# A change to a kernel

A Trainium2 kernel in raw Bass. Each change is traced through the code before it is run; then its result is given, and at the end why.

## The inputs

From the reference program:

~~~python
kernel_name = 'mk_seq_postln_d1_jaxref_r8_22b9d2'
_drawn_inputs = setup_inputs
def setup_inputs(seed: int=0):
    np.random.seed(seed)
    _w = jnp.asarray
    def _L0_attn_setup():
        import jax, jax.numpy as jnp
        import numpy as np
        B, S, E, H = (8, 128, 128, 16)
        EPS = 0.001
        key = jax.random.key(seed)
        ks = jax.random.split(key, 5)
        x = jax.random.normal(ks[0], (B, S, E), dtype=jnp.float32)
        Wq = jax.random.normal(ks[1], (E, E), dtype=jnp.float32) * 0.02
        Wk = jax.random.normal(ks[2], (E, E), dtype=jnp.float32) * 0.02
        Wv = jax.random.normal(ks[3], (E, E), dtype=jnp.float32) * 0.02
        rel_table = jax.random.normal(ks[4], (2 * S - 1, H), dtype=jnp.float32) * 0.02
        gamma = jnp.ones((E,), dtype=jnp.float32)
        beta = jnp.zeros((E,), dtype=jnp.float32)
        return {'x': x, 'Wq': Wq, 'Wk': Wk, 'Wv': Wv, 'rel_table': rel_table, 'gamma': gamma, 'beta': beta}
    _L0_attn_in = _L0_attn_setup()
    def _L0_ffn_setup():
        import jax, jax.numpy as jnp
        import numpy as np
        TOP_K = 4
        key = jax.random.key(seed)
        ks = jax.random.split(key, 5)
        B, T, D = (2, 128, 128)
        P, PD = (32, 32)
        return {'x': jax.random.normal(ks[0], (B, T, D), dtype=jnp.float32), 'hasher_w': jax.random.normal(ks[1], (PD, D), dtype=jnp.float32) * 0.03, 'keys': jax.random.normal(ks[2], (P, PD), dtype=jnp.float32) * 0.1, 'values_down': jax.random.normal(ks[3], (P, D, PD), dtype=jnp.float32) * 0.01, 'values_up': jax.random.normal(ks[4], (P, PD, D), dtype=jnp.float32) * 0.01, 'scale': jnp.full((1,), 0.1, dtype=jnp.float32)}
    _L0_ffn_in = _L0_ffn_setup()
    _d = {'L0_attn_x': _L0_attn_in['x'], 'L0_attn_Wq': _L0_attn_in['Wq'], 'L0_attn_Wk': _L0_attn_in['Wk'], 'L0_attn_Wv': _L0_attn_in['Wv'], 'L0_attn_rel_table': _L0_attn_in['rel_table'], 'L0_attn_gamma': _L0_attn_in['gamma'], 'L0_attn_beta': _L0_attn_in['beta'], 'L0_ffn_hasher_w': _L0_ffn_in['hasher_w'], 'L0_ffn_keys': _L0_ffn_in['keys'], 'L0_ffn_values_down': _L0_ffn_in['values_down'], 'L0_ffn_values_up': _L0_ffn_in['values_up'], 'L0_ffn_scale': _L0_ffn_in['scale']}
    _x0 = _d['L0_attn_x']
    _d['L0_attn_x'] = jax.random.normal(jax.random.fold_in(jax.random.key(seed), 1), (4, 512, 128), dtype=_x0.dtype)
    del _x0
    return _d
def setup_inputs(seed=0):
    import zlib
    import numpy as np
    out = dict(_drawn_inputs(seed))
    spreads = {'L0_attn_gamma': (1.0, 0.2), 'L0_attn_beta': (0.0, 0.1)}
    factors = {'L0_attn_Wq': 8.0,
     'L0_attn_Wk': 8.0,
     'L0_ffn_hasher_w': 42.005,
     'L0_ffn_keys': 41.407,
     'L0_ffn_values_down': 44.173,
     'L0_ffn_values_up': 40.714}
    for name, (base, spread) in spreads.items():
        noise = np.random.default_rng([zlib.crc32(name.encode()), seed]).standard_normal(out[name].shape)
        drawn = base * np.exp(spread * noise) if base else spread * noise
        out[name] = jnp.asarray(drawn.astype(out[name].dtype))
    for name, factor in factors.items():
        out[name] = (out[name] * factor).astype(out[name].dtype)
    return out
~~~

## The kernel

This version passes the check below. Parts that the changes do not touch are left out, as marked.

~~~python
import concourse.bass as bass
from concourse import mybir
from contextlib import ExitStack
def bass_postln_attention_product_key_ffn(nc, x, w_q, w_k, w_v, rel_table, gamma, beta,
                                          hasher_w, keys, values_down, values_up, ffn_scale, out):
    F32, BF16 = mybir.dt.float32, mybir.dt.bfloat16
    ALU, ACT, AX = mybir.AluOpType, mybir.ActivationFunctionType, mybir.AxisListType
    B, S, E = x.shape
    H = rel_table.shape[1]
    D = E // H
    P = 128
    C = S // P
    J = 4
    G = H // J
    U = G * C
    NE, PD = keys.shape
    NJ = P // PD
    FJ = NE // NJ
    PAIRS, HALF_TILE = G // 2, 16
    TOPK = 4
    PARTS = 3
    TERMS = PARTS * PARTS * D
    SHIFT_ROW = TERMS
    SCORE_SCALE = float(E) ** -0.5
    LEAD = 7
    EARLY = (LEAD - 1) * C
    HPB = S // H
    LAST = rel_table.shape[0] - 1
    NWIN = S
# ... lines 30 to 33 left out
    CG = sum(constant_from((g + 1) * J - 1) == 0 for g in range(G))
# ... lines 35 to 38 left out
    with ctx:
# ... lines 40 to 43 left out
        def sem(name):
            return ctx.enter_context(nc.semaphore(name))
        ident, ident_bf = sb("ident", [P, P]), sb("ident_bf", [P, P], BF16)
        minus_half, zeros = sb("minus_half", [P, C]), sb("zeros", [P, NE])
        wq_sb, wk_sb, wv_sb = sb("wq_sb", [P, E]), sb("wk_sb", [P, E]), sb("wv_sb", [P, E])
        gamma_sb, beta_sb = sb("gamma_sb", [P, E]), sb("beta_sb", [P, E])
        hasher_sb, keys_sb, keys_t = sb("hasher_sb", [PD, E]), sb("keys_sb", [NE, PD]), sb("keys_t", [PD, NE])
        sim_w = sb("sim_w", [P, NE])
# ... lines 52 to 55 left out
        rel_t = sb("rel_t", [P, NWIN])
        x_sb = sb("x_sb", [P, B, C, E])
        x_t = sb("x_t", [P, 2, S])
        parts = sb("parts", [P, B, 2, PARTS, S], BF16)
        resid = sb("resid", [P, 2, 2, S])
        v_all = sb("v_all", [P, C, H, B, D])
        v_cur = sb("v_cur", [P, C, H, TILE])
        q_stack, k_stack = sb("q_stack", [P, H, S], BF16), sb("k_stack", [P, H, S], BF16)
        neg_max = sb("neg_max", [P, 2, J * C])
        shift_parts = sb("shift_parts", [P, P // (J * C), J * C], BF16)
# ... lines 66 to 71 left out
        bias_t = sb("bias_t", [P, 2, S])
# ... lines 73 to 79 left out
        sim, top = sb("sim", [P, C, NE]), sb("top", [P, C, 8])
        sdiff, sexp = sb("sdiff", [P, C, NE]), sb("sexp", [P, C, NE])
        above, ties, rank = sb("above", [P, C, NE]), sb("ties", [P, C, NE]), sb("rank", [P, C, NE])
        keep, mask, wexp = sb("keep", [P, C, NE]), sb("mask", [P, C, NE]), sb("wexp", [P, C, NE])
        n_above, wsum, winv, wscale = sb("n_above", [P, C]), sb("wsum", [P, C]), sb("winv", [P, C]), sb("wscale", [P, C])
        w_tok, w_res = sb("w_tok", [P, C, NE]), sb("w_res", [P, C, NE])
        w_parts, w_t = sb("w_parts", [P, C, PARTS, NE], BF16), sb("w_t", [PARTS * NE, S], BF16)
        spread = sb("spread", [PARTS * NE, FJ, NJ, PD], BF16)
# ... lines 88 to 90 left out
        y, y_out = sb("y", [P, C, E]), sb("y_out", [P, C, E])
        st_ps = pb("st_ps", [P, 3, S])
        sm_ps = pb("sm_ps", [P, 2, S])
        ov_ps = pb("ov_ps", [P, S])
        mi_ps = pb("mi_ps", [P, S])
        si_ps = pb("si_ps", [P, S])
        stack_dram = nc.dram_tensor("stack_dram", [B, 2, H, D * PARTS * PARTS, S], BF16, kind="Internal").ap()
        rel_dram = nc.dram_tensor("rel_dram", [NWIN + P // H, H], F32, kind="Internal").ap()
        waits_met = sem("waits_met")
        consts_made, stack_set = sem("consts_made"), sem("stack_set")
        x_loaded = [sem(f"x_loaded{b}") for b in range(B)]
# ... lines 102 to 113 stand in the diff
            sem("bias_mm"), sem("bias_copied"), sem("bias_turned"), sem("bias_kept"))
        scores_ready, probs_ready, pv_done = sem("scores_ready"), sem("probs_ready"), sem("pv_done")
        sm_ready, max_ready = sem("sm_ready"), sem("max_ready")
        shift_chain, shift_split = sem("shift_chain"), sem("shift_split")
        v_ready, o_copied, rsum_ready = sem("v_ready"), sem("o_copied"), sem("rsum_ready")
        xb_ready = sem("xb_ready")
        misc_ready, misc_done, hidden_made = sem("misc_ready"), sem("misc_done"), sem("hidden_made")
        side_ready, side_done = sem("side_ready"), sem("side_done")
        dve_step, pool_step, act_step = sem("dve_step"), sem("pool_step"), sem("act_step")
        spread_made, w_split, w_chain = sem("spread_made"), sem("w_split"), sem("w_chain")
        tail_spread, tail_copied = sem("tail_spread"), sem("tail_copied")
        tail_made, late_step, late_pool = sem("tail_made"), sem("late_step"), sem("late_pool")
        weighed, tail_weighed = sem("weighed"), sem("tail_weighed")
        y_made, y_stored = sem("y_made"), sem("y_stored")
        def maxima_of(t, u, more):
            if t == 0 and u < C:
                return [divmod(k, C) for k in range(EARLY + u * (C + 1), EARLY + (u + 1) * (C + 1))]
            return [(u + LEAD, c) for c in range(C) if more or u + LEAD < U]
# ... lines 132 to 171 left out
        def down_bank(t, j):
            return st_ps[:, j % 3, :] if t == B else mi_ps[:, :]
        def tail_bank(j):
            return [ov_ps[:, :], sm_ps[:, 0, :], sm_ps[:, 1, :], mi_ps[:, :]][j % 4]
        def score_bank(k):
            return 1 if k == U * J - 1 else k % 3
        def scores_since(k):
            return next(n for n in range(1, 5) if score_bank((k - n) % (U * J)) == score_bank(k))
# ... lines 180 to 182 left out
        POOL_STEPS = ["bias", "aeps", "acentre", "apow", "ascale", "gamma", "resid", "beps", "bcentre", "bpow",
# ... lines 184 to 190 left out
        def pool_at(f, name):
            tail = f == B - 1
            if name in LATE_POOL:
                return f * len(LATE_POOL) + ((LATE_POOL_TAIL if tail else LATE_POOL).index(name) + 1)
# ... lines 195 to 204 stand in the diff
            return t == 0
        def apart(engine):
            engine.sem_inc(waits_met, 1)
        def rounds(engine, round_):
            for t, kind in enumerate(KINDS):
# ... lines 210 to 212 left out
        def _(sp):
            def load_slice(t, g):
                if not is0(t):
                    sp.wait_ge(scores_ready, (t - 1) * (J * U) + J * C * (g + 1))
                    apart(sp)
                for a, stack in enumerate((q_stack, k_stack)):
                    src = stack_dram[t, a, g * J:(g + 1) * J]
                    sp.dma_start(stack[0:TERMS, g * J:(g + 1) * J, :], src.rearrange("h r s -> r h s")) \
                      .then_inc(stack_loaded[g], 16)
            def load_shift(t, g):
                sp.wait_ge(misc_done, shift_job(t, g, is_kept))
                sp.dma_start(q_stack[SHIFT_ROW:SHIFT_ROW + PARTS, g * J:(g + 1) * J, :]
                             .rearrange("i h (c q) -> i (h c) q", c=C), shift_rows[:, :]).then_inc(shift_loaded[g], 16)
            sp.sem_inc(y_stored, 1)
            for b in range(B):
                sp.dma_start(x_sb[:, b], x[b].rearrange("(c p) e -> p c e", p=P)).then_inc(x_loaded[b], 16)
                if b == 0:
                    for dst, src in ((wq_sb, w_q), (wk_sb, w_k), (wv_sb, w_v)):
                        sp.dma_start(dst[:], src).then_inc(proj_loaded, 16)
            sp.dma_start(beta_sb[:], bass.AP(beta.tensor, 0, [[0, P], [1, E]])).then_inc(beta_loaded, 16)
            sp.dma_start(rel_dram[0:LAST + 1, :], rel_table).then_inc(rel_written, 16)
            sp.dma_start(rel_dram[LAST + 1:, :],
                         bass.AP(rel_table.tensor, LAST * H, [[0, NWIN + P // H - LAST - 1], [1, H]])).then_inc(rel_written, 16)
            sp.wait_ge(rel_written, 32)
            sp.dma_start(rel_win[:], bass.AP(rel_dram.tensor, 0, [[H, P], [H * P, NWIN // P], [1, P]])) \
              .then_inc(rel_loaded, 16)
            sp.dma_start(hasher_sb[:], hasher_w).then_inc(keys_loaded, 16)
            sp.dma_start(keys_sb[:], keys).then_inc(keys_loaded, 16)
            def write_parts(b, heads, written):
                for a in range(2):
                    sp.wait_ge(*((first_split, a + 1) if b == 0 else (low_made, split_count(b, a))))
                    rows = stack_dram[b, a, heads].rearrange("h (d i j) s -> (h d) i j s", i=PARTS, j=PARTS)
                    for n in range(PARTS):
                        dst = rows[:, :, n, :] if a == 0 else rows[:, n, :, :]
                        sp.dma_start(dst, parts[heads.start * D:heads.stop * D, b, a]).then_inc(written, 16)
# ... lines 248 to 254 stand in the diff
                load_slice(0, g)
            load_shift(0, 0)
            sp.dma_start(gamma_sb[:], bass.AP(gamma.tensor, 0, [[0, P], [1, E]])).then_inc(rows_loaded, 16)
            sp.dma_start(scale_sb[:], bass.AP(ffn_scale.tensor, 0, [[0, P], [1, 1]])).then_inc(rows_loaded, 16)
            write_parts(1, slice(0, H), parts_written[1])
            sp.dma_start(down_sb[:], values_down.rearrange("n d p -> d n p")).then_inc(experts_loaded, 16)
            sp.dma_start(up_sb[:], values_up.rearrange("(j n) p d -> (n p) j d", j=FJ)).then_inc(experts_loaded, 16)
            def round_(t, attention, experts, more, late):
                if attention:
                    if not is0(t):
                        load_slice(t, G - 1)
                    load_shift(t, 1)
                    for b in [1] if t == 0 else range(2, B) if t == 1 else []:
                        sp.wait_ge(parts_written[b], 2 * PARTS * 16)
                    if more:
                        load_slice(t + 1, 0)
                    load_shift(t, 2)
                    if is0(t):
# ... lines 273 to 285 left out
            def store(f):
                sp.wait_ge(y_made, f + 1)
                apart(sp)
                sp.dma_start(out[f].rearrange("(c p) e -> p c e", p=P), y_out[:]).then_inc(y_stored, 16)
            rounds(sp, round_)
            store(B - 1)
            sp.wait_ge(y_stored, 16 * B + 1)
        @block.gpsimd
        def _(pool):
            def split_shift(t, g):
                n, m = t * G + g, neg_max[:, g % 2, :]
                pool.wait_ge(max_ready, n * (J * C) + J * C)
                if not (is0(t) and g == 0):
                    pool.wait_ge(misc_ready, shift_job(t, g - 1, is_misc) if g else shift_job(t - 1, G - 1, is_misc))
                    apart(pool)
                nc.gpsimd.tensor_copy(shift_parts[:, 0, :], m).then_inc(shift_chain, 1)
                pool.wait_ge(shift_chain, n * 3 + 1)
                nc.gpsimd.tensor_sub(shift_res[:], m, shift_parts[:, 0, :]).then_inc(shift_chain, 1)
                pool.wait_ge(shift_chain, n * 3 + 2)
                apart(pool)
                nc.gpsimd.tensor_copy(shift_parts[:, 1, :], shift_res[:]).then_inc(shift_chain, 1)
                pool.wait_ge(shift_chain, n * 3 + 3)
                nc.gpsimd.tensor_sub(shift_parts[:, 2, :], shift_res[:], shift_parts[:, 1, :]).then_inc(shift_split, 1)
            def fetch_values(t, g):
                if not is0(t):
                    pool.wait_ge(pv_done, (t - 1) * U + C * (g + 1))
                    apart(pool)
                first = HALF_TILE * (g % 2)
                nc.gpsimd.tensor_copy(v_cur[:, :, g * J:(g + 1) * J, first:first + D],
                                      v_all[:, :, g * J:(g + 1) * J, t, :]).then_inc(v_ready, 1)
            def norm(f, k, eps, dst, src, centre=True):
                made, done = (late_step, late_pool) if k == "c" else (dve_step, pool_step)
                m, v, scale = (late_mv, late_veps, late_rstd) if k == "c" else (mv, veps, rstd)
                pool.wait_ge(made, dve_at(f, k + "mv"))
                apart(pool)
                nc.gpsimd.tensor_scalar(v[:], m[:, :, 1], eps, None, ALU.add).then_inc(done, 1)
# ... lines 322 to 348 left out
            def low_parts(b):
                for a in range(2):
                    pool.wait_ge(mid_made, split_count(b, a))
                    nc.gpsimd.tensor_sub(parts[:, b, a, 2, :], resid[:, b % 2, a], parts[:, b, a, 1, :]) \
                        .then_inc(low_made, 1)
            nc.gpsimd.memset(ident[:], 0.0).then_inc(consts_made, 1)
            pool.wait_ge(consts_made, 1)
            nc.gpsimd.affine_select(out=ident[:], in_=ident[:], compare_op=ALU.not_equal, fill=1.0, base=0,
                                    pattern=[[-1, P]], channel_multiplier=1).then_inc(consts_made, 1)
            two_ones = 1.0019378662109375
            pool.wait_ge(consts_made, 2)
            nc.gpsimd.memset(k_stack[64:96].bitcast(F32), two_ones).then_inc(stack_set, 1)
            pool.wait_ge(stack_set, 1)
            nc.gpsimd.memset(v_cur[:], 0.0).then_inc(consts_made, 1)
            nc.gpsimd.memset(minus_half[:], -0.5).then_inc(consts_made, 1)
            nc.gpsimd.memset(zeros[:], 0.0).then_inc(consts_made, 1)
            nc.gpsimd.memset(shift_parts[:], 0.0).then_inc(consts_made, 1)
            pool.wait_ge(consts_made, 6)
            nc.gpsimd.tensor_copy(ident_bf[:], ident[:]).then_inc(consts_made, 1)
            for half in range(2):
                sums = v_cur[:].rearrange("p c (n k j) w -> p c n k j w", n=PAIRS, k=2)[:, :, :, half]
                last = HALF_TILE * half + D
# ... lines 371 to 390 stand in the diff
                if i:
                    pool.wait_ge(spread_made, i)
                nc.gpsimd.tensor_copy(spread[rows], ident[rows, rows].rearrange("r (j n) -> r j n", j=FJ).unsqueeze(3)
                                      .to_broadcast([NE, FJ, NJ, PD])).then_inc(spread_made, 1)
            pool.wait_ge(spread_made, PARTS)
            def round_(t, attention, experts, more, late):
                f = t - 1
                if attention and not is0(t):
                    fetch_values(t, G - 1)
                if experts and attention:
                    pool.wait_ge(misc_done, job(t, f"o{PAIRS - 1}", is_kept))
                    nc.gpsimd.tensor_tensor(z[:].rearrange("p c (h d) -> p c h d", d=D),
                                            attn[:].rearrange("p c (h d) -> p c h d", d=D),
# ... lines 404 to 409 stand in the diff
                    late_norm(t - 2)
                elif experts:
                    norm(f, "a", EPS_ATTENTION, z[:], z[:]).then_inc(pool_step, 1)
                    pool.wait_ge(pool_step, pool_at(f, "ascale"))
                    nc.gpsimd.tensor_tensor(z[:], z[:], gamma_sb[:].unsqueeze(1).to_broadcast([P, C, E]),
                                            ALU.mult).then_inc(pool_step, 1)
                    pool.wait_ge(pool_step, pool_at(f, "gamma"))
                    nc.gpsimd.tensor_tensor(z[:], z[:], x_sb[:, f], ALU.add).then_inc(pool_step, 1)
                    if late:
                        pool.wait_ge(side_done, job(t, f"up{FJ - 1}", is_side))
# ... lines 420 to 425 stand in the diff
                        fetch_values(t + 1, 0)
                if experts:
                    pool.wait_ge(dve_step, dve_at(f, "top"))
                    nc.gpsimd.tensor_tensor(sdiff[:], sim[:], top[:, :, 0:1].to_broadcast([P, C, NE]),
                                            ALU.subtract).then_inc(pool_step, 1)
                if attention:
# ... lines 432 to 437 stand in the diff
                        weigh(f, t, j)
                if attention:
                    if more:
# ... lines 441 to 450 left out
        @block.scalar
        def _(act):
            def copy(dst, src, scale=1.0):
# ... lines 454 to 489 stand in the diff
                copy(turned[:, 0:n, :], made)
                copy(turned[:, n:, :], made[:, n - 1:n, :].to_broadcast([P, H - n, HPB])).then_inc(bias_copied, 1)
            def bias_keep(g):
                act.wait_ge(bias_turned, g - CG + 1)
                copy(bias_v[:, :, g * J:(g + 1) * J].rearrange("p c j b d -> p c (j b d)"),
                     bias_banks(g)[1].rearrange("p (c n) -> p c n", c=C)).then_inc(bias_kept, 1)
            def bias_spread():
# ... lines 497 to 503 stand in the diff
                    act.wait_ge(shift_loaded[(g - 1) % G], 16 * (t if g == 0 else t + 1))
# ... lines 505 to 517 stand in the diff
                n = t * U + u
                act.wait_ge(scores_ready, J * n + j + 1)
                if j == 0 and not (is0(t) and u < 2):
                    act.wait_ge(pv_done, n - 1)
                nc.scalar.activation(probs[:, u % 2, j, :], st_ps[:, score_bank(u * J + j), :], ACT.Exp,
                                     scale=SCORE_SCALE).then_inc(probs_ready, 1)
            def o_copy(t, n, in_round):
                act.wait_ge(pv_done, t * U + 2 * C * (n + 1))
                if not (is0(t) and n == 0):
                    name = f"o{(n - 1) % PAIRS}"
                    act.wait_ge(*((side_ready, job(in_round, name, is_side)) if is_side(name) else
                                  (misc_ready, job(in_round, name, is_misc))))
                copy(o_sb[:], ov_ps[:]).then_inc(o_copied, 1)
            def expert_copy(t, name):
                f = t - 1
                if name == "x1t":
                    act.wait_ge(side_ready, job(t, name, is_side))
                    copy(x1_t[:], si_ps[:]).then_inc(side_done, 1)
                    return
                if name == "sim":
                    act.wait_ge(side_ready, job(t, name, is_side))
                    copy(sim[:].rearrange("p c n -> p (c n)"), si_ps[:, 0:C * NE]).then_inc(side_done, 1)
                    return
                if name == "wt":
                    act.wait_ge(side_ready, job(t, name, is_side))
                    copy(w_t[:], si_bf[0:PARTS * NE, 0:S]).then_inc(side_done, 1)
                elif name in SPREAD:
# ... lines 545 to 548 left out
                    copy(w_rows[:, j], si_ps[:]).then_inc(side_done, 1)
                else:
                    act.wait_ge(misc_ready, job(t, name, is_misc))
                    j = int(name[4:])
                    nc.scalar.activation(tanh_sb[:, j % 3, :], down_bank(t, j), ACT.Tanh, scale=0.5).then_inc(act_step, 1)
            def round_(t, attention, experts, more, late):
                def copies(half):
                    for name in half:
                        if name.startswith("shift") and here(name, attention, experts, more, late):
                            shift_copy(*((t, int(name[5:])) if name != "shift0" else (t + 1, 0)))
                        elif name in ("x1t", "sim", "wt") + SPREAD or name.startswith("down"):
                            if here(name, attention, experts, more, late):
                                expert_copy(t, name)
                for u in range(U):
                    before, behind = JOBS.get(u, ([], []))
# ... lines 564 to 569 stand in the diff
                        o_copy(t, 0, t)
                    copies(before)
                    if u == 7 and experts:
                        act.wait_ge(pool_step, pool_at(t - 1, "sdiff"))
# ... lines 574 to 578 left out
            for n, j in enumerate(TAIL_POOL):
                act.wait_ge(tail_spread, j + 1)
                copy(w_rows[:, j], tail_bank(j)).then_inc(tail_copied, 1)
        @block.vector
# ... lines 583 to 599 stand in the diff
                dve.wait_ge(sm_ready, C * n + c + 1)
                if pos % J == 0 and c == 0 and not (is0(t) and pos // J < 2):
                    dve.wait_ge(shift_split, t * G + pos // J - 1)
                col = (pos % J) * C + c
                nc.vector.tensor_reduce(neg_max[:, g % 2, col:col + 1], sm_ps[:, c % 2, :], AX.X, ALU.max,
                                        negate=True).then_inc(max_ready, 1)
            for k in range(EARLY):
                maximum(0, *divmod(k, C))
            def attend(t, n, in_round):
# ... lines 609 to 611 left out
                else:
                    dve.wait_ge(misc_ready, job(in_round, name, is_misc))
                bank, done = (si_ps, side_done) if is_side(name) else (mi_ps, misc_done)
                o = bank[:].rearrange("p (c j k w) -> p c j k w", c=C, j=J, k=2)
                nc.vector.reciprocal(rsum[:], o[:, :, :, :, D]).then_inc(rsum_ready, 1)
                dve.wait_ge(rsum_ready, t * PAIRS + n + 1)
                for k in range(2):
                    g = 2 * n + k
                    i = nc.vector.tensor_tensor(attn[:, :, g * J * D:(g + 1) * J * D].rearrange("p c (j d) -> p c j d", d=D),
# ... lines 621 to 644 left out
            def hidden(t, j):
                dve.wait_ge(act_step, act_at(t - 1, f"tanh{j}"))
                nc.vector.scalar_tensor_tensor(out=hid[:, j], in0=tanh_sb[:, j % 3, :], scalar=1.0, in1=down_bank(t, j),
                                               op0=ALU.add, op1=ALU.mult).then_inc(hidden_made, 1)
            def tail_norms(f):
# ... lines 650 to 657 left out
                nc.vector.tensor_tensor(z[:].rearrange("p c (h d) -> p c h d", d=D),
                                        attn[:].rearrange("p c (h d) -> p c h d", d=D),
                                        bias_v[:, :, :, f, :], ALU.add).then_inc(tail_made, 1)
# ... lines 661 to 667 left out
                nc.vector.tensor_tensor(z[:], z[:], x_sb[:, f], ALU.add).then_inc(tail_made, 1)
# ... lines 669 to 675 left out
            def expert_steps(t, u, s, attention, late):
# ... lines 677 to 691 left out
                elif at == ((3, 1) if late else (4, 0)):
                    dve.wait_ge(pool_step, pool_at(f, "resid"))
# ... lines 694 to 747 left out
            def late_y(f, in_round):
                dve.wait_ge(side_ready, job(in_round, f"up{FJ - 1}", is_side))
                nc.vector.scalar_tensor_tensor(out=flat(y), in0=flat(x1), scalar=2.0, in1=si_ps[:],
                                               op0=ALU.mult, op1=ALU.add).then_inc(side_done, 1)
# ... lines 752 to 754 left out
            def round_(t, attention, experts, more, late):
                for u in range(U):
                    maxima = maxima_of(t, u, more) if attention else []
                    for s in range(C):
# ... lines 759 to 762 left out
                        if late and attention:
# ... lines 764 to 767 left out
                            elif (u, s) == (4, 3):
# ... lines 769 to 784 left out
                i = nc.vector.tensor_scalar(y_out[:, c, :], y[:, c, :], late_mv[:, c, 0:1], late_rstd[:, c:c + 1],
                                            ALU.subtract, ALU.mult)
            i.then_inc(y_made, 1)
        @block.tensor
# ... lines 789 to 826 stand in the diff
                                 k_stack[0:SHIFT_ROW, h, :], start=True, stop=True).then_inc(sm_ready, 1)
            def scores(t, u, j):
                n, g, kc, k = t * U + u, u // C, u % C, u * J + j
                if j == 0 and kc == 0:
                    pe.wait_ge(shift_loaded[g], 16 * t + 16)
                if not (is0(t) and k < 3):
                    pe.wait_ge(probs_ready, J * n + j + 1 - scores_since(k))
                nc.tensor.matmul(st_ps[:, score_bank(k), :],
                                 k_stack[0:SHIFT_ROW + PARTS, g * J + j, kc * P:(kc + 1) * P],
                                 q_stack[0:SHIFT_ROW + PARTS, g * J + j, :], start=True, stop=True).then_inc(scores_ready, 1)
            def values(t, u):
                n, g, kc = t * U + u, u // C, u % C
                if kc == 0:
                    pe.wait_ge(v_ready, t * G + g + 1)
                    if g % 2 == 0 and not (is0(t) and g == 0):
                        pe.wait_ge(o_copied, t * PAIRS + g // 2)
                pe.wait_ge(probs_ready, J * n + J)
                for j in range(J):
                    i = nc.tensor.matmul(ov_ps[j * TILE:(j + 1) * TILE, :], v_cur[:, kc, g * J + j, :],
                                         probs[:, u % 2, j, :], start=(g % 2 == 0 and kc == 0),
                                         stop=(g % 2 == 1 and kc == C - 1))
                i.then_inc(pv_done, 1)
            def turn(dst, src, idn):
                return nc.tensor.transpose(dst, src, idn)
# ... lines 851 to 865 left out
            def misc(t, name, kind):
# ... lines 867 to 891 left out
                elif name.startswith("shift"):
                    g = int(name[5:])
                    pe.wait_ge(shift_split, (t + 1 if g == 0 else t) * G + g + 1)
# ... lines 895 to 907 left out
                elif name == "wt":
                    pe.wait_ge(w_split, f + 1)
                    pe.wait_ge(spread_made, PARTS)
                    for c in range(C):
                        i = turn(si_bf[0:PARTS * NE, c * P:(c + 1) * P], w_parts[:, c].rearrange("p i n -> p (i n)"),
                                 ident_bf[:])
                elif name in SPREAD:
# ... lines 915 to 924 left out
                return nc.tensor.matmul(bank, spread[:, j].rearrange("r n p -> r (n p)"), w_t[:], start=True, stop=True)
            early = [divmod(k, C) for k in range(EARLY)]
            def early_maxima(n, most=J * C + 2):
# ... lines 928 to 964 stand in the diff
                        h = g * J + j
                        window = bass.AP(rel_t, S - 1 - HPB * h + (P // H) * kc, [[pitch, P], [HPB, n], [-1, HPB]])
                        i = nc.tensor.matmul(bias_banks(g)[0][j * TILE:(j + 1) * TILE, 0:n * HPB],
# ... lines 968 to 987 stand in the diff
                    for name in half:
                        if here(name, *kind):
                            misc(t, name, kind)
                for u in range(U):
# ... lines 992 to 1042 left out
~~~

## The check

Each version is built for the chip and then run in the instruction-level simulator with its race detector on. The run must end, and the outputs must be finite and agree with the reference within bounds. A version can fail by a data race, a semaphore race, a deadlock, NaN or inf, wrong values, a read of memory that it has not written, or a refusal by the build. The simulator fills memory that was never written with NaN and refuses most reads of bytes that still belong to an earlier tile.

## Change 1, to the kernel above

~~~diff
--- before.py
+++ after.py
@@ -102,12 +102,14 @@
         proj_loaded, rows_loaded, beta_loaded = sem("proj_loaded"), sem("rows_loaded"), sem("beta_loaded")
         rel_written, rel_loaded = sem("rel_written"), sem("rel_loaded")
         keys_loaded, experts_loaded = sem("keys_loaded"), sem("experts_loaded")
-        prep_mm, prep_copied, resid_made = sem("prep_mm"), sem("prep_copied"), sem("resid_made")
+        x_turned, q_made, k_made, v_made = sem("x_turned"), sem("q_made"), sem("k_made"), sem("v_made")
+        xt_copied, v_copied, lead_made, resid_made = sem("xt_copied"), sem("v_copied"), sem("lead_made"), sem("resid_made")
         first_mid, first_split, mid_made, low_made = sem("first_mid"), sem("first_split"), sem("mid_made"), sem("low_made")
         last_copied, last_resid = sem("last_copied"), sem("last_resid")
         first_written = sem("first_written")
         parts_written = [sem(f"parts_written{b}") for b in range(B)]
         stack_loaded = [sem(f"stack_loaded{g}") for g in range(G)]
+        first_loaded = [sem(f"first_loaded{n}") for n in range(J // 2)]
         shift_loaded = [sem(f"shift_loaded{g}") for g in range(G)]
         table_mm, table_copied = sem("table_mm"), sem("table_copied")
         bias_mm, bias_copied, bias_turned, bias_kept = (
@@ -195,10 +197,15 @@
             return f * len(POOL_STEPS) + ((POOL_TAIL if tail else POOL_STEPS).index(name) + 1)
         def act_at(f, name):
             return f * len(ACT_STEPS) + (ACT_STEPS.index(name) + 1)
-        def prep_banks(b):
-            return [(st_ps[:, 0, :], st_ps[:, 1, :], st_ps[:, 2, :]), (ov_ps[:, :], mi_ps[:, :], si_ps[:, :])][b % 2]
+        def turned_bank(b):
+            return ov_ps[:, :] if b % 2 else st_ps[:, 0, :]
+        def projected_bank(b, a):
+            return [(st_ps[:, 1, :], st_ps[:, 2, :]), (mi_ps[:, :], si_ps[:, :]), (mi_ps[:, :], si_ps[:, :]),
+                    (ov_ps[:, :], si_ps[:, :])][b][a]
         def bias_banks(g):
-            return [(st_ps[:, 0, :], st_ps[:, 2, :]), (st_ps[:, 1, :], st_ps[:, 0, :])][(g - CG) % 2]
+            return [(st_ps[:, 2, :], st_ps[:, 0, :]), (st_ps[:, 1, :], st_ps[:, 2, :])][g - CG]
+        def late_count(b, a):
+            return 2 * (b - 2) + a + 1
         def split_count(b, a):
             return 2 * (b - 1) + a + 1
         def is0(t):
@@ -248,7 +255,10 @@
             write_parts(0, slice(0, J), first_written)
             sp.wait_ge(first_written, 2 * PARTS * 16)
             sp.wait_ge(stack_set, 1)
-            load_slice(0, 0)
+            for first in range(0, J, 2):
+                for a, stack in enumerate((q_stack, k_stack)):
+                    sp.dma_start(stack[0:TERMS, first:first + 2, :],
+                                 stack_dram[0, a, first:first + 2].rearrange("h r s -> r h s")).then_inc(first_loaded[first // 2], 16)
             write_parts(0, slice(J, H), parts_written[0])
             sp.wait_ge(parts_written[0], 2 * PARTS * 16)
             for g in range(1, G):
@@ -371,20 +381,24 @@
                 for n in range(PAIRS):
                     i = nc.gpsimd.memset(sums[:, :, n, :, last:last + 1], 1.0)
             i.then_inc(consts_made, 1)
-            pool.wait_ge(beta_loaded, 16)
-            for b in range(B):
-                pool.wait_ge(prep_mm, 4 * b + 1)
-                nc.gpsimd.tensor_tensor(x_sb[:, b], x_sb[:, b], beta_sb[:].unsqueeze(1).to_broadcast([P, C, E]),
-                                        ALU.add).then_inc(xb_ready, 1)
-                if b >= 2:
-                    low_parts(b - 1)
+            def late_resid(b):
+                for a in range(2):
+                    pool.wait_ge(last_copied, late_count(b, a))
+                    nc.gpsimd.tensor_sub(resid[:, b % 2, a], resid[:, b % 2, a], parts[:, b, a, 0, :]) \
+                        .then_inc(last_resid, 1)
+            def add_beta():
+                pool.wait_ge(beta_loaded, 16)
+                pool.wait_ge(x_turned, B)
+                for b in range(B):
+                    nc.gpsimd.tensor_tensor(x_sb[:, b], x_sb[:, b], beta_sb[:].unsqueeze(1).to_broadcast([P, C, E]),
+                                            ALU.add).then_inc(xb_ready, 1)
+            low_parts(1)
+            pool.wait_ge(v_copied, 1)
             for g in range(G):
                 fetch_values(0, g)
-            for a in range(2):
-                pool.wait_ge(last_copied, a + 1)
-                nc.gpsimd.tensor_sub(resid[:, 1, a], resid[:, 1, a], parts[:, B - 1, a, 0, :]).then_inc(last_resid, 1)
+            late_resid(2)
             split_shift(0, 0)
-            low_parts(B - 1)
+            late_resid(3)
             for i in range(PARTS):
                 rows = slice(i * NE, (i + 1) * NE)
                 pool.wait_ge(consts_made, 8)
@@ -404,6 +418,8 @@
                                             bias_v[:, :, :, f, :], ALU.add).then_inc(pool_step, 1)
                 if attention:
                     split_shift(t, 1)
+                if is0(t):
+                    low_parts(2)
                 if experts and not attention:
                     norm(f, "a", EPS_ATTENTION, None, None, centre=False)
                     norm(f, "b", EPS_LN, None, None, centre=False)
@@ -420,6 +436,8 @@
                     norm(f, "b", EPS_LN, x1[:], z[:]).then_inc(pool_step, 1)
                 if attention:
                     split_shift(t, 2)
+                    if is0(t):
+                        low_parts(3)
                     if late:
                         late_norm(t - 2)
                     if more:
@@ -432,6 +450,8 @@
                     if more:
                         fetch_values(t + 1, 1)
                     split_shift(t, 3)
+                if is0(t):
+                    add_beta()
                 if experts:
                     split_weights(f)
                     for j in range(FJ // 2) if attention else TAIL_POOL:
@@ -454,36 +474,39 @@
                 return nc.scalar.activation(dst, src, ACT.Copy, scale=scale)
             def middle_parts(b):
                 for a in range(2):
-                    act.wait_ge(*((last_resid, a + 1) if b == B - 1 else (resid_made, 2 * b + a + 1)))
+                    act.wait_ge(*((last_resid, late_count(b, a)) if b >= 2 else (resid_made, 2 * b + a + 1)))
                     copy(parts[:, b, a, 1, :], resid[:, b % 2, a]).then_inc(mid_made if b else first_mid, 1)
-            for b in range(B):
-                turned, q_made, k_made = prep_banks(b)
-                act.wait_ge(prep_mm, 4 * b + 1)
-                copy(x_t[:, b % 2, :], turned).then_inc(prep_copied, 1)
+            def turned_copy(b):
+                act.wait_ge(x_turned, b + 1)
+                copy(x_t[:, b % 2, :], turned_bank(b)).then_inc(xt_copied, 1)
+            def leading_part(b, a):
+                act.wait_ge(k_made if a else q_made, b + 1)
+                copy(parts[:, b, a, 0, :], projected_bank(b, a)).then_inc(lead_made, 1)
                 if b >= 2:
-                    middle_parts(b - 1)
-                for a, made in enumerate((q_made, k_made)):
-                    act.wait_ge(prep_mm, 4 * b + 2 + a)
-                    copy(parts[:, b, a, 0, :], made).then_inc(prep_copied, 1)
-                    if b == B - 1:
-                        act.wait_ge(low_made, split_count(b - 2, a))
-                        copy(resid[:, 1, a], made).then_inc(last_copied, 1)
-                if b == 0:
-                    middle_parts(0)
-                act.wait_ge(prep_mm, 4 * b + 4)
+                    act.wait_ge(*((first_split, a + 1) if b == 2 else (low_made, split_count(1, a))))
+                    copy(resid[:, b % 2, a], projected_bank(b, a)).then_inc(last_copied, 1)
+            def values_copy(b):
+                act.wait_ge(v_made, b + 1)
                 copy(v_all[:, :, :, b, :].rearrange("p c h d -> p (c h) d"),
-                     turned.rearrange("p (n d) -> p n d", d=D)).then_inc(prep_copied, 1)
+                     turned_bank(b).rearrange("p (n d) -> p n d", d=D)).then_inc(v_copied, 1)
+            turned_copy(0)
+            leading_part(0, 0)
+            leading_part(0, 1)
+            middle_parts(0)
+            values_copy(0)
+            turned_copy(1)
+            leading_part(1, 0)
+            leading_part(1, 1)
+            values_copy(1)
+            turned_copy(2)
+            middle_parts(1)
+            values_copy(2)
+            turned_copy(3)
+            values_copy(3)
             act.wait_ge(table_mm, 1)
             copy(rel_t[:], st_ps[:, 0, :]).then_inc(table_copied, 1)
-            act.wait_ge(table_mm, 2)
-            copy(keys_t[:], st_ps[0:PD, 1, 0:NE]).then_inc(table_copied, 1)
-            act.wait_ge(table_mm, 3)
-            copy(sim_w[:], st_ps[:, 2, 0:NE]).then_inc(table_copied, 1)
-            middle_parts(B - 1)
             def bias_copy(g):
                 act.wait_ge(bias_mm, g - CG + 2)
-                if g >= CG + 2:
-                    act.wait_ge(bias_turned, g - CG - 1)
                 n = constant_from((g + 1) * J - 1) + 1
                 turned = bias_t[:, g % 2, :].rearrange("p (a r) -> p r a", r=H)
                 made = bias_banks(g)[0][:, 0:n * HPB].rearrange("p (r a) -> p r a", r=n)
@@ -497,7 +520,7 @@
                 act.wait_ge(bias_mm, 1)
                 n = CG * J * B * D
                 copy(bias_v[:, :, 0:CG * J].rearrange("p c h b d -> p c (h b d)"),
-                     st_ps[:, 2, 0:n].unsqueeze(1).to_broadcast([P, C, n])).then_inc(bias_kept, 1)
+                     st_ps[:, 1, 0:n].unsqueeze(1).to_broadcast([P, C, n])).then_inc(bias_kept, 1)
             def shift_copy(t, g):
                 act.wait_ge(misc_ready, shift_job(t, g, is_misc))
                 if not (is0(t) and g == 0):
@@ -505,13 +528,18 @@
                 copy(shift_rows[:, :], mi_bf[0:PARTS * J * C, 0:P]).then_inc(misc_done, 1)
             mi_bf, si_bf = mi_ps[:, :].bitcast(BF16), si_ps[:, :].bitcast(BF16)
             bias_spread()
-            for g in range(CG, G):
-                bias_copy(g)
-                if g == CG:
-                    shift_copy(0, 0)
-                if g > CG:
-                    bias_keep(g - 1)
-            bias_keep(G - 1)
+            bias_copy(CG)
+            act.wait_ge(table_mm, 2)
+            copy(keys_t[:], st_ps[0:PD, 0, 0:NE]).then_inc(table_copied, 1)
+            act.wait_ge(table_mm, 3)
+            copy(sim_w[:], st_ps[:, 0, 0:NE]).then_inc(table_copied, 1)
+            for b in range(2, B):
+                for a in range(2):
+                    leading_part(b, a)
+            shift_copy(0, 0)
+            bias_keep(CG)
+            bias_copy(CG + 1)
+            bias_keep(CG + 1)
             act.wait_ge(rows_loaded, 32)
             copy(half_scale[:], scale_sb[:], 0.5).then_inc(table_copied, 1)
             def exp(t, u, j):
@@ -564,6 +592,8 @@
                     if attention:
                         for j in range(J - 1):
                             exp(t, u, j)
+                    if is0(t) and u in (1, 3):
+                        middle_parts(2 + u // 2)
                     if u == 0 and experts:
                         o_copy(t - 1, PAIRS - 1, t - 1)
                     if u == 2 * C and attention:
@@ -583,17 +613,15 @@
         def _(dve):
             def resids(b):
                 for a in range(2):
-                    dve.wait_ge(prep_copied, 4 * b + 2 + a)
-                    if b >= 2:
-                        dve.wait_ge(first_split, a + 1)
-                    nc.vector.tensor_sub(resid[:, b % 2, a], prep_banks(b)[1 + a], parts[:, b, a, 0, :]) \
+                    dve.wait_ge(lead_made, 2 * b + a + 1)
+                    nc.vector.tensor_sub(resid[:, b % 2, a], projected_bank(b, a), parts[:, b, a, 0, :]) \
                         .then_inc(resid_made, 1)
                 if b == 0:
                     for a in range(2):
                         dve.wait_ge(first_mid, a + 1)
                         nc.vector.tensor_sub(parts[:, b, a, 2, :], resid[:, 0, a], parts[:, b, a, 1, :]) \
                             .then_inc(first_split, 1)
-            for b in range(B - 1):
+            for b in range(2):
                 resids(b)
             def maximum(t, pos, c):
                 n, g = t * U + pos, (pos // J) % G
@@ -789,38 +817,42 @@
         def _(pe):
             mi_bf, si_bf = mi_ps[:, :].bitcast(BF16), si_ps[:, :].bitcast(BF16)
             pitch = rel_t[:, :].ap[0][0]
-            def prep(b):
+            def turn_x(b):
                 if b == 0:
                     pe.wait_ge(consts_made, 2)
                 pe.wait_ge(x_loaded[b], 16)
                 if b >= 2:
-                    pe.wait_ge(prep_copied, 4 * (b - 2) + 4)
-                    pe.wait_ge(resid_made, 2 * (b - 2) + 2)
-                turned, q_made, k_made = prep_banks(b)
+                    pe.wait_ge(v_copied, b - 1)
                 for c in range(C):
-                    i = nc.tensor.transpose(turned[:, c * P:(c + 1) * P], x_sb[:, b, c, :], ident[:])
-                i.then_inc(prep_mm, 1)
-                if b == B - 1:
-                    early_maxima(2)
+                    i = nc.tensor.transpose(turned_bank(b)[:, c * P:(c + 1) * P], x_sb[:, b, c, :], ident[:])
+                i.then_inc(x_turned, 1)
+            def project(b, a):
+                pe.wait_ge(xt_copied, b + 1)
                 if b == 0:
                     pe.wait_ge(proj_loaded, 48)
-                pe.wait_ge(prep_copied, 4 * b + 1)
+                elif b == 2:
+                    pe.wait_ge(lead_made, 3 + a)
+                    pe.wait_ge(resid_made, 3 + a)
+                elif b == 3:
+                    pe.wait_ge(*((last_copied, late_count(2, 1)) if a else (v_copied, B)))
+                nc.tensor.matmul(projected_bank(b, a), (wk_sb if a else wq_sb)[:], x_t[:, b % 2, :],
+                                 start=True, stop=True).then_inc(k_made if a else q_made, 1)
+            def project_values(b):
+                pe.wait_ge(xt_copied, b + 1)
                 xt = x_t[:, b % 2, :]
-                nc.tensor.matmul(q_made, wq_sb[:], xt, start=True, stop=True).then_inc(prep_mm, 1)
-                if b == B - 1:
-                    early_maxima(1)
-                nc.tensor.matmul(k_made, wk_sb[:], xt, start=True, stop=True).then_inc(prep_mm, 1)
-                if b == B - 1:
-                    early_maxima(1)
                 for c in range(C):
-                    i = nc.tensor.matmul(turned[:, c * P:(c + 1) * P], xt[:, c * P:(c + 1) * P],
+                    i = nc.tensor.matmul(turned_bank(b)[:, c * P:(c + 1) * P], xt[:, c * P:(c + 1) * P],
                                          wv_sb[:], start=True, stop=True)
-                i.then_inc(prep_mm, 1)
+                i.then_inc(v_made, 1)
             def maximum_scores(t, pos, c):
                 n, h = t * U + pos, pos % U
                 k = C * n + c
                 if pos % J == 0 and c == 0:
-                    pe.wait_ge(stack_loaded[pos // J % G], 32 * (t + pos // U) + 32)
+                    g, b = pos // J % G, t + pos // U
+                    if k:
+                        pe.wait_ge(stack_loaded[g], 32 * (b + 1 if g else b))
+                if k in (0, 2 * C):
+                    pe.wait_ge(first_loaded[k // (2 * C)], 32)
                 if not (is0(t) and pos == 0 and c < 2):
                     pe.wait_ge(max_ready, k - 1)
                 nc.tensor.matmul(sm_ps[:, c % 2, :], q_stack[0:SHIFT_ROW, h, c * P:(c + 1) * P],
@@ -928,37 +960,29 @@
                 for _ in range(n):
                     if early and EARLY - len(early) < most:
                         maximum_scores(0, *early.pop(0))
-            for b in range(B):
-                prep(b)
-            early_maxima(2)
+            for b in range(2):
+                turn_x(b)
+                project(b, 0)
+                project(b, 1)
+                project_values(b)
+            for b in range(2, B):
+                turn_x(b)
+                project_values(b)
             pe.wait_ge(rel_loaded, 16)
-            pe.wait_ge(prep_copied, 4 * (B - 1) + 4)
-            pe.wait_ge(resid_made, 2 * (B - 2) + 2)
+            pe.wait_ge(v_copied, 3)
             for n in range(NWIN // P):
                 i = turn(st_ps[:, 0, n * P:(n + 1) * P], rel_win[:, n, :], ident[:])
             i.then_inc(table_mm, 1)
-            pe.wait_ge(keys_loaded, 32)
-            early_maxima(1)
-            turn(st_ps[0:PD, 1, 0:NE], keys_sb[:], ident[0:NE, 0:NE]).then_inc(table_mm, 1)
-            early_maxima(1)
-            pe.wait_ge(table_copied, 2)
-            nc.tensor.matmul(st_ps[:, 2, 0:NE], hasher_sb[:], keys_t[:], start=True, stop=True).then_inc(table_mm, 1)
-            pe.wait_ge(table_copied, 3)
+            pe.wait_ge(table_copied, 1)
+            pe.wait_ge(v_copied, B)
+            pe.wait_ge(resid_made, 1)
             for kc in range(C):
-                i = nc.tensor.matmul(st_ps[:, 2, 0:CG * J * B * D], rel_t[:, LAST:LAST + P],
+                i = nc.tensor.matmul(st_ps[:, 1, 0:CG * J * B * D], rel_t[:, LAST:LAST + P],
                                      v_all[:, kc, 0:CG * J].rearrange("p h b d -> p (h b d)"),
                                      start=(kc == 0), stop=(kc == C - 1))
-                early_maxima(1 + kc % 2)
             i.then_inc(bias_mm, 1)
-            def bias_turn(g):
-                pe.wait_ge(bias_copied, g - CG + 1)
-                pe.wait_ge(bias_kept, g - CG + 1) if g == CG else pe.wait_ge(bias_copied, 2)
-                for c in range(C):
-                    i = turn(bias_banks(g)[1][:, c * P:(c + 1) * P], bias_t[:, g % 2, c * P:(c + 1) * P], ident[:])
-                i.then_inc(bias_turned, 1)
-            for g in range(CG, G):
-                if g >= CG + 2:
-                    pe.wait_ge(bias_copied, g - CG - 1)
+            def bias_product(g, maxima_each, most):
+                pe.wait_ge(*((resid_made, 2) if g == CG else (bias_kept, 1)))
                 n = constant_from((g + 1) * J - 1) + 1
                 for kc in range(C):
                     for j in range(J):
@@ -968,20 +992,36 @@
                                              v_all[:, kc, h].rearrange("p b d -> p (b d)"), window, start=(kc == 0), stop=(kc == C - 1))
                     if kc == C - 1:
                         i.then_inc(bias_mm, 1)
-                    early_maxima(1, J * C + 2 if g == CG else EARLY)
-                if g == CG:
-                    early_maxima(EARLY)
-                    pe.wait_ge(last_copied, 2)
-                    pe.wait_ge(consts_made, 8)
-                    pe.wait_ge(shift_split, 1)
-                    turn(mi_bf[:, 0:P], shift_parts[:].rearrange("p i n -> p (i n)"), ident_bf[:]) \
-                        .then_inc(misc_ready, 1)
-                if g > CG:
-                    bias_turn(g - 1)
-                    early_maxima(2, EARLY)
-            bias_turn(G - 1)
+                    early_maxima(maxima_each, most)
+            def bias_turn(g):
+                pe.wait_ge(bias_copied, g - CG + 1)
+                pe.wait_ge(*((table_copied, 3) if g == CG else (bias_copied, 1)))
+                for c in range(C):
+                    i = turn(bias_banks(g)[1][:, c * P:(c + 1) * P], bias_t[:, g % 2, c * P:(c + 1) * P], ident[:])
+                i.then_inc(bias_turned, 1)
+            BEFORE_SHIFT = J * C + 2
+            bias_product(CG, 1, BEFORE_SHIFT)
+            pe.wait_ge(keys_loaded, 32)
+            turn(st_ps[0:PD, 0, 0:NE], keys_sb[:], ident[0:NE, 0:NE]).then_inc(table_mm, 1)
+            early_maxima(2, BEFORE_SHIFT)
+            pe.wait_ge(table_copied, 2)
+            nc.tensor.matmul(st_ps[:, 0, 0:NE], hasher_sb[:], keys_t[:], start=True, stop=True).then_inc(table_mm, 1)
+            for b in range(2, B):
+                for a in range(2):
+                    project(b, a)
+                    early_maxima(2, BEFORE_SHIFT)
+            early_maxima(EARLY, BEFORE_SHIFT)
+            pe.wait_ge(last_copied, late_count(2, 0))
+            pe.wait_ge(consts_made, 8)
+            pe.wait_ge(shift_split, 1)
+            turn(mi_bf[:, 0:P], shift_parts[:].rearrange("p i n -> p (i n)"), ident_bf[:]).then_inc(misc_ready, 1)
+            bias_turn(CG)
+            bias_product(CG + 1, 1, EARLY)
+            early_maxima(1, EARLY)
+            bias_turn(CG + 1)
             early_maxima(EARLY, EARLY)
-            pe.wait_ge(bias_kept, G - CG + 1)
+            pe.wait_ge(last_copied, late_count(3, 1))
+            pe.wait_ge(bias_kept, 3)
             def round_(t, attention, experts, more, late):
                 kind = (attention, experts, more, late)
                 def jobs(half):
~~~

### Trace

1. Hunks in order.
 - Semaphores: `prep_mm`/`prep_copied` become `x_turned`, `q_made`, `k_made`, `v_made`, `xt_copied`, `v_copied`, `lead_made`. Two `first_loaded` are added.
 - Banks: `turned_bank` uses st0/ov. `projected_bank` uses st1,st2 / mi,si / mi,si / ov,si. `bias_banks` is (st2,st0), (st1,st2).
 - SP: slice 0 is loaded in two head pairs on `first_loaded`.
 - GpSimd: `low_parts(1)`, `late_resid(2)` and `late_resid(3)` are in the prologue. `low_parts(2)`, `low_parts(3)` and `add_beta` move into round 0.
 - ScalarE: prologue reordered, `middle_parts(2)` and `middle_parts(3)` at u = 1 and 3, `bias_spread` reads st1.
 - VectorE: `resids` for b = 0, 1 only.
 - PE: `turn_x`, `project`, `project_values`; `maximum_scores` has new waits; table, bias and projection order is changed.

2. Constants: B=4, C=4, J=4, G=4, U=16, EARLY=24, TERMS=72. `bias_banks` has two entries indexed by `g - CG`, so it needs G-CG=2. The unrolled CG and CG+1, and `bias_kept` 3 in place of `G - CG + 1`, agree with CG=2. The defining line of `constant_from` is left out.

3. PE prologue banks.
 - `turn_x(0)` writes st0. `project(0,·)` waits `xt_copied` 1 and writes st1, st2. `project_values(0)` rewrites st0 after `xt_copied` 1.
 - b=1 uses ov, mi, si, all fresh.
 - `turn_x(2)` waits `v_copied` 1, so st0 has been read. `turn_x(3)` waits `v_copied` 2, so ov has been read.
 - Does `turned_copy(2)` overwrite x_t slot 0 under a reader? ScalarE has passed `q_made` 1, `k_made` 1 and `v_made` 1 by then. Slot 1 before `turned_copy(3)` has q, k and v at 2. Both close.

4. Does the prologue hang? ScalarE's `middle_parts(0)` waits `resid_made` 1, 2; VectorE gives these after `lead_made` 1, 2. VectorE then waits `first_mid` and gives `first_split`. `middle_parts(1)` waits `resid_made` 3, 4, from `lead_made` 3, 4. None waits on later PE work. `values_copy(3)` needs only `v_made` 4, and the table turn only `v_copied` 3, so there is no cycle.

5. ScalarE against VectorE on one bank: VectorE reads st1 after `lead_made` 1 while ScalarE reads st2, and reads st2 after `lead_made` 2. For b=1, mi and si go the same way. The PSUM rule on two engines in one bank holds.

6. Table and bias banks.
 - rel goes to st0 after `v_copied` 3; ScalarE copies it and raises `table_copied` to 1.
 - The constant product writes st1 after `resid_made` 1, so both readers of q(0) have finished. It reads v_all after `v_copied` 4.
 - `bias_product(CG)` writes st2 after `resid_made` 2.
 - keys go to st0 after `table_copied` 1. The hasher product goes to st0 after `table_copied` 2.
 - `bias_turn(CG)` writes st0 after `table_copied` 3.
 - `bias_product(CG+1)` writes st1 after `bias_kept` 1, the st1 read in `bias_spread`.
 - `bias_turn(CG+1)` writes st2 after `bias_copied` 2, which covers `bias_copy(CG)`'s read of st2.
 - ScalarE follows the same order: spread, copy CG, keys, sim_w, four `leading_part`, shift, keep, copy, keep.

7. Late projections.
 - `project(2,a)` waits `lead_made` 3+a and `resid_made` 3+a, covering both readers of mi, then si.
 - `project(3,0)` writes ov after `v_copied` 4. `project(3,1)` writes si after `last_copied` 2.
 - The shift turn writes mi after `last_copied` 1.
 - Before the rounds PE waits `last_copied` 4 and `bias_kept` 3, so ov, si and st0..st2 are free.

8. resid reuse. For b=2, ScalarE writes slot 0 after `first_split` a+1, VectorE's last read. For b=3 it writes slot 1 after `low_made` 1+a, GpSimd's read. `late_resid` waits `last_copied` 1, 2 and then 3, 4, matching `late_count`. `middle_parts` waits `last_resid` 1..4. `mid_made` runs 1,2 / 3,4 / 5,6, which is `split_count`. Counts agree.

9. Slice loads. Each `first_loaded` gets two DMAs, so 32 means both landed, as the Trainium skill's DMA page requires of a full count. k=0 waits `first_loaded[0]`; k=8 (head 2) waits `first_loaded[1]`. k=16 has g=1, b=0 and waits `stack_loaded[1]` 32. For g=0 the count is now one load behind: b=1 waits 32, b=2 waits 64, and slice 0 no longer increments it. `32 * (b + 1 if g else b)` gives just that. SP waits `first_written` and `stack_set` before the pair loads.

10. Could the shift chain lock up? PE issues k=0..3 inside the CG product, 4 and 5 after the keys, 6..13 around the four projections, then 14..17. VectorE is free after `resids(1)`. GpSimd reaches `split_shift(0,0)` after `late_resid(2)`, which needs only `project(2,·)`, issued before PE waits `shift_split` 1. `late_resid(3)` comes later and needs `project(3,·)`, also already issued. SP loads slice 1 before `load_shift(0,0)`, so k=16 can run.

11. Round 0. GpSimd's `low_parts(2)` follows `split_shift(0,1)`, whose `max_ready` 32 arrives in u=1 (24, then 29, 34). It waits `mid_made` 4 from ScalarE at u=1, which needs only `last_resid` 2. `low_parts(3)` follows `split_shift(0,2)`, whose 48 arrives at u=4, after ScalarE's u=3. Nothing ScalarE needs by u=3 appears to sit behind these; the JOBS table is left out, but group 2's maxima end at u=4. SP's writes of parts 2 and 3 stand in left-out lines, after `load_shift(0,2)`; `low_parts(3)` does not wait on them.

12. v_cur and x_sb. `fetch_values(0,g)` waits `v_copied` 1, the writer of v_all's b=0 columns. Later batches are covered because GpSimd has since waited `last_copied`, incremented by ScalarE after `values_copy(3)` on its FIFO queue. `add_beta` waits `beta_loaded` and `x_turned` 4, so every transpose of x_sb has finished. Its first printed reader is GpSimd in round 1, behind `pool.wait_ge(pool_step, pool_at(f, "gamma"))`, which counts GpSimd compute issued after `add_beta`. Expert work starts at t=1.

13. Legality: GpSimd touches only SBUF in the new calls; every matmul target is one bank; each new semaphore is incremented by one engine, or by DMAs awaited in full.

14. No fault was found. The riskiest new access is the reuse of si and mi by `project(2,·)` and `project(3,1)`, closed by `pe.wait_ge(resid_made, 3 + a)` and `last_copied` `late_count(2, 1)`. The forecast is a pass; the residual risk lies in left-out lines on JOBS and SP's round.

Verdict before the run: it passes the check (chance of passing: 84 in 100).

### Result

The version passed the check. It also gave the right result on a Trainium2 chip.

## Why change 1 passed

A near version failed with a semaphore race:

~~~text
SemaphoreRace: PE (I-2640) waits for semaphore $133 stack_loaded0 >= 32, which can be met by SP (I-77) (incremented it to 16), SP (I-78) (incremented it to 32) and also by SP (I-79) (incremented it to 48), SP (I-80) (incremented it to 64): on hardware the wait may pass after either.
~~~

From that version to this one:

~~~diff
--- before.py
+++ after.py
@@ -110,4 +110,5 @@
         parts_written = [sem(f"parts_written{b}") for b in range(B)]
         stack_loaded = [sem(f"stack_loaded{g}") for g in range(G)]
+        first_loaded = [sem(f"first_loaded{n}") for n in range(J // 2)]
         shift_loaded = [sem(f"shift_loaded{g}") for g in range(G)]
         table_mm, table_copied = sem("table_mm"), sem("table_copied")
@@ -258,5 +259,5 @@
                 for a, stack in enumerate((q_stack, k_stack)):
                     sp.dma_start(stack[0:TERMS, first:first + 2, :],
-                                 stack_dram[0, a, first:first + 2].rearrange("h r s -> r h s")).then_inc(stack_loaded[0], 16)
+                                 stack_dram[0, a, first:first + 2].rearrange("h r s -> r h s")).then_inc(first_loaded[first // 2], 16)
             write_parts(0, slice(J, H), parts_written[0])
             sp.wait_ge(parts_written[0], 2 * PARTS * 16)
@@ -849,7 +850,8 @@
                 if pos % J == 0 and c == 0:
                     g, b = pos // J % G, t + pos // U
-                    pe.wait_ge(stack_loaded[g], 32 * (b + 1) + (32 if g == 0 and b else 0))
-                elif k == 2 * C:
-                    pe.wait_ge(stack_loaded[0], 64)
+                    if k:
+                        pe.wait_ge(stack_loaded[g], 32 * (b + 1 if g else b))
+                if k in (0, 2 * C):
+                    pe.wait_ge(first_loaded[k // (2 * C)], 32)
                 if not (is0(t) and pos == 0 and c < 2):
                     pe.wait_ge(max_ready, k - 1)
~~~

The easiest place to break is the split load of slice 0. It is now four DMAs, two per head pair: `for first in range(0, J, 2)` with the inner loop over `q_stack` and `k_stack`. PE must start on the first pair without waiting for the second.

In the near version all four incremented `stack_loaded[0]`, and PE waited for 32 before the first pair. The message names that wait: SP (I-77) and (I-78) could meet it, and so could (I-79) and (I-80), the second pair's DMAs, because nothing ordered their increments after the wait or after the first pair's increments. The rule comes from the message and from the Trainium skill's DMA page: DMAs in flight complete independently, and when they share a semaphore a partial count does not say which bytes have landed.

Here each pair has its own semaphore, `.then_inc(first_loaded[first // 2], 16)`. Two increments of 16 make 32, so `pe.wait_ge(first_loaded[k // (2 * C)], 32)`, at k = 0 and k = 8, is met only when both DMAs of that pair are complete. Since slice 0 no longer adds to `stack_loaded[0]`, its later waits are `32 * (b + 1 if g else b)`: 32 for batch 1, 64 for batch 2. For g = 1 to 3 the count stays 32 * (b + 1).

The trace in hindsight. The forecast was right. Step 9 decided it: two DMAs per `first_loaded`, the full count of 32 at k = 0 and k = 8, and the lagged count for g = 0. The near version's message bears on exactly that point. Step 14 ranked the reuse of `si` and `mi` as riskiest; the near version's run singles out the loads instead. Step 4's "the table turn only `v_copied` 3" leaves out the printed `pe.wait_ge(rel_loaded, 16)`; SP raises that count without waiting on PE, so its conclusion of no cycle stands. Steps 2 and 11 rested partly on left-out lines: `constant_from`, JOBS and SP's round. The pass shows no failure there in the simulator, and the chip run gave the right result; the unseen lines themselves remain unread.

To carry over. When one DMA load is split so that a consumer can start on its first part, check that each part awaited separately has its own semaphore, or that the later part's increments are ordered after the earlier wait or after the earlier part's increments, and recount every later threshold on the old semaphore.
